# Prologue rescheduling: earlier load of sample 2's x quads on the sync queue and earlier DVE transposes of that sample around the first sample's statistics

A Trainium2 kernel in raw Bass, reviewed for correctness before it was run.

## The reference

~~~python
import numpy as np
import jax
import jax.numpy as jnp
def _softmax(x, axis=-1):
    return jax.nn.softmax(x, axis=axis)
def _gelu(x):
    return jax.nn.gelu(x, approximate=True)
def _silu(x):
    return jax.nn.silu(x)
def _sigmoid(x):
    return jax.nn.sigmoid(x)
def _layernorm(x, axis=-1, eps=1e-05):
    m = jnp.mean(x, axis=axis, keepdims=True)
    v = jnp.var(x, axis=axis, keepdims=True)
    return (x - m) / jnp.sqrt(v + eps)
def _scatter_add(tgt, idx, src, axis=0):
    return tgt.at[idx].add(src)
def _segment_sum(src, seg, n):
    return jax.ops.segment_sum(src, seg, n)
kernel_name = 'mk_cond_resid_d2_seqx_r2_25264b'
def setup_inputs(seed: int=0):
    np.random.seed(seed)
    _w = jnp.asarray
    def _rec_inputs():
        import jax
        import jax.numpy as jnp
        _rk = jax.random.key(seed)
        x = -7.109e-05 + 0.9999 * jax.random.normal(jax.random.fold_in(_rk, 1), (32, 512, 512), jnp.float32)
        _lenS = 512 - jax.random.randint(jax.random.fold_in(_rk, 7), (32,), 0, max(1, 512 // 4) + 1, jnp.int32)
        _lenS2 = 512 - jax.random.randint(jax.random.fold_in(_rk, 8), (32,), 0, max(1, 512 // 4) + 1, jnp.int32)
        itok_B_0_8 = jax.random.randint(jax.random.fold_in(_rk, 11), (32,), 0, 9, jnp.int32)
        itok_B_0_30 = jax.random.randint(jax.random.fold_in(_rk, 12), (32,), 0, 31, jnp.int32)
        return (x, itok_B_0_8, itok_B_0_30)
    x, itok_B_0_8, itok_B_0_30 = _rec_inputs()
    def _L0_cond_setup():
        import jax, jax.numpy as jnp
        import numpy as np
        LN_EPS = 1e-05
        key = jax.random.key(seed)
        ks = jax.random.split(key, 8)
        B, S, H, A, L = (32, 1024, 512, 128, 10)
        return {'hidden_states': jax.random.normal(ks[0], (B, S, H), dtype=jnp.float32), 'language_ids': jax.random.randint(ks[1], (B,), 0, L, dtype=jnp.int64), 'W1': jax.random.normal(ks[2], (L, H, A), dtype=jnp.float32) * (1.0 / np.sqrt(H)), 'b1': jnp.zeros((L, A), dtype=jnp.float32), 'W2': jax.random.normal(ks[3], (L, A, H), dtype=jnp.float32) * (1.0 / np.sqrt(A)), 'b2': jnp.zeros((L, H), dtype=jnp.float32), 'gamma': jnp.ones((L, H), dtype=jnp.float32), 'beta': jnp.zeros((L, H), dtype=jnp.float32)}
    _L0_cond_all = _L0_cond_setup()
    _L0_cond_in = {k: v for k, v in _L0_cond_all.items() if k in ('W1', 'b1', 'W2', 'b2', 'gamma', 'beta')}
    del _L0_cond_all
    def _L1_cond_setup():
        import jax, jax.numpy as jnp
        import numpy as np
        C, I, O = (32, 512, 512)
        B, T = (64, 256)
        key = jax.random.key(seed)
        kx, kc, kw, kb = jax.random.split(key, 4)
        x = jax.random.normal(kx, (B, T, I), dtype=jnp.float32)
        cat_ids = jax.random.randint(kc, (B,), 0, C)
        W = 0.02 * jax.random.normal(kw, (C, I, O), dtype=jnp.float32)
        b = jnp.zeros((C, O), dtype=jnp.float32)
        return {'x': x, 'cat_ids': cat_ids, 'W': W, 'b': b}
    _L1_cond_all = _L1_cond_setup()
    _L1_cond_in = {k: v for k, v in _L1_cond_all.items() if k in ('W', 'b')}
    del _L1_cond_all
    return {'x': x, 'itok_B_0_8': itok_B_0_8, 'itok_B_0_30': itok_B_0_30, 'L0_cond_W1': _L0_cond_in['W1'], 'L0_cond_b1': _L0_cond_in['b1'], 'L0_cond_W2': _L0_cond_in['W2'], 'L0_cond_b2': _L0_cond_in['b2'], 'L0_cond_gamma': _L0_cond_in['gamma'], 'L0_cond_beta': _L0_cond_in['beta'], 'L1_cond_W': _L1_cond_in['W'], 'L1_cond_b': _L1_cond_in['b']}
def reference(x, itok_B_0_8, itok_B_0_30, L0_cond_W1, L0_cond_b1, L0_cond_W2, L0_cond_b2, L0_cond_gamma, L0_cond_beta, L1_cond_W, L1_cond_b):
    import jax
    import jax.numpy as jnp
    def _L0_cond_ref(hidden_states, language_ids, W1, b1, W2, b2, gamma, beta):
        import jax, jax.numpy as jnp
        import numpy as np
        LN_EPS = 1e-05
        w1 = W1[language_ids]
        w2 = W2[language_ids]
        h = jnp.einsum('bsh,bha->bsa', hidden_states, w1) + b1[language_ids][:, None, :]
        h = jax.nn.relu(h)
        adapted = jnp.einsum('bsa,bah->bsh', h, w2) + b2[language_ids][:, None, :]
        x = hidden_states + adapted
        mean = jnp.mean(x, axis=-1, keepdims=True)
        var = jnp.mean(jnp.square(x - mean), axis=-1, keepdims=True)
        normed = (x - mean) * jax.lax.rsqrt(var + LN_EPS)
        return normed * gamma[language_ids][:, None, :] + beta[language_ids][:, None, :]
    def _L1_cond_ref(x, cat_ids, W, b):
        import jax, jax.numpy as jnp
        import numpy as np
        C, I, O = (32, 512, 512)
        B, T = (64, 256)
        selected_W = W[cat_ids]
        selected_b = b[cat_ids]
        if x.ndim == 2:
            return jnp.einsum('bi,bio->bo', x, selected_W) + selected_b
        return jnp.einsum('bti,bio->bto', x, selected_W) + selected_b[:, None, :]
    x = x + _L0_cond_ref(x, itok_B_0_8, L0_cond_W1, L0_cond_b1, L0_cond_W2, L0_cond_b2, L0_cond_gamma, L0_cond_beta)
    x = x + _L1_cond_ref(x, itok_B_0_30, L1_cond_W, L1_cond_b)
    return x
_drawn_inputs = setup_inputs
def setup_inputs(seed=0):
    import zlib
    import numpy as np
    out = dict(_drawn_inputs(seed))
    spreads = {'L0_cond_b1': (0.0, 0.1),
     'L0_cond_b2': (0.0, 0.1),
     'L0_cond_gamma': (1.0, 0.2),
     'L0_cond_beta': (0.0, 0.1),
     'L1_cond_b': (0.0, 0.1)}
    factors = {}
    for name, (base, spread) in spreads.items():
        noise = np.random.default_rng([zlib.crc32(name.encode()), seed]).standard_normal(out[name].shape)
        drawn = base * np.exp(spread * noise) if base else spread * noise
        out[name] = jnp.asarray(drawn.astype(out[name].dtype))
    for name, factor in factors.items():
        out[name] = (out[name] * factor).astype(out[name].dtype)
    return out
~~~

## The kernel before

This version passed the check below.

Parts that the change does not touch are left out, as marked.

~~~python
import concourse.bass as bass
from concourse import mybir
from contextlib import ExitStack
ROUND = 6
class Step:
    def __init__(self, h, p):
        self.h, self.p = h, p
        self.b, self.x = p % 2, p % 3
    def sample(self, back):
        return ROUND * self.h + (self.p - back)
    def pairs(self, back):
        return ROUND // 2 * self.h + (self.p - back) // 2
    def count(self, per, back, more):
        return (ROUND * per) * self.h + (per * (self.p - back) + more)
    def since(self, k):
        return ROUND * self.h + self.p >= k if isinstance(self.h, int) else k <= 2 + ROUND
    def last(self, s):
        return isinstance(self.h, int) and ROUND * self.h + self.p == s
def adapter_then_conditional_linear(nc, x, lang_ids, cat_ids, W1, b1, W2, b2, gamma, beta, W, b, out):
    F32 = mybir.dt.float32
    F32R = mybir.dt.float32r
    I32 = mybir.dt.int32
    ALU = mybir.AluOpType
    ACT = mybir.ActivationFunctionType
    S, T, H = x.shape
    L, _, A = W1.shape
    G = W.shape[0]
    P = 128
    NT = T // P
    NC = H // P
    NP = 2 * NC + 1
    NS = 3
    EPS = 1e-5
    assert A == P and NT == 4 and NC == 4 and S % ROUND == 2 and S > 2 * ROUND
    NQ, SQ = 4, 32
    NB = T // SQ
    x_rows = x.rearrange("s (t p) h -> s p t h", p=P)
    x_quads = x.rearrange("s (b j) (q f) -> s q j b f", j=SQ, q=NQ)
    out_rows = out.rearrange("s (t p) h -> s p t h", p=P)
    w1_rows = W1.rearrange("l (p c) a -> l p c a", p=P)
# ... lines 41 to 44 left out
    with ctx:
        def sb(name, shape, dt=F32):
            return ctx.enter_context(nc.sbuf_tensor(name, shape, dt))
        def bank(name):
            return ctx.enter_context(nc.psum_tensor(name, [P, 512], F32))
        def sem(name):
            return ctx.enter_context(nc.semaphore(name))
# ... lines 52 to 110 left out
        rows_in = sem("rows_in")
        first_x_in = [sem(f"first_x_in{t}") for t in range(NT - 1)]
        first_b1_in = [sem(f"first_b1_in{i}") for i in range(2)]
        xq_in = [sem(f"xq_in{i}") for i in range(2)]
        x_in = [sem(f"x_in{i}") for i in range(2)]
        w1_in = [sem(f"w1_in{i}") for i in range(2)]
        w2_in = [sem(f"w2_in{i}") for i in range(2)]
        b2_in = [sem(f"b2_in{i}") for i in range(2)]
        params_in = [sem(f"params_in{i}") for i in range(2)]
        w_in = [sem(f"w_in{i}") for i in range(2)]
        b_in = [sem(f"b_in{i}") for i in range(2)]
        stored = [sem(f"stored{i}") for i in range(2)]
        table_turned = sem("table_turned")
        first_xT_turned = sem("first_xT_turned")
        up_done = sem("up_done")
        down_done = sem("down_done")
        nT_done = sem("nT_done")
        linear_done = sem("linear_done")
        w2_hi_done = sem("w2_hi_done")
        norm_done = sem("norm_done")
        x1_hi_done = sem("x1_hi_done")
        w_hi_done = sem("w_hi_done")
        relu_done = sem("relu_done")
        h_hi_done = sem("h_hi_done")
        sq_done = sem("sq_done")
        std_done = sem("std_done")
        zeros_done = sem("zeros_done")
        table_done = sem("table_done")
        xT_done = sem("xT_done")
        x1_done = sem("x1_done")
        x1_lo_done = sem("x1_lo_done")
        h_lo_done = sem("h_lo_done")
        y_done = sem("y_done")
        mean_done = sem("mean_done")
        stat_done = sem("stat_done")
        rstd_only_done = sem("rstd_only_done")
        rstd_done = sem("rstd_done")
        out_done = sem("out_done")
        ident_done = sem("ident_done")
        w2_lo_done = sem("w2_lo_done")
        first_w2_lo_done = sem("first_w2_lo_done")
        diag_done = sem("diag_done")
        x_b2_done = sem("x_b2_done")
        w_lo_done = sem("w_lo_done")
        w1_hi_done = sem("w1_hi_done")
        xs_hi_done = sem("xs_hi_done")
        w1_lo_done = sem("w1_lo_done")
        xs_lo_done = sem("xs_lo_done")
        OUT_CREDIT = 2
        STORE_CREDIT = 16
        block = ctx.enter_context(nc.Block())
        @block.sync
        def _(sp):
            def sample_id(which, s, count):
                return sp.value_load(ids[0:1, which, bass.ds(s, 1)], min_val=0, max_val=count - 1)
            def load_x_quads(s, p, quads=(0, 1)):
                for n in quads:
                    sp.dma_start(x_quad[p][quad(n), :, :],
                                 x_quads[bass.ds(s, 1), n].rearrange("o j b f -> j (o b) f")
                                 ).then_inc(xq_in[p], 16)
            def load_x(s, p):
                sp.dma_start(x_tok[p][:, :, :], x_rows[bass.ds(s, 1)].rearrange("o p t h -> p (o t) h")
                             ).then_inc(x_in[p], 16)
            def load_w1(lang, p):
                sp.dma_start(w1_raw[p][:, :, :], w1_rows[bass.ds(lang, 1)].rearrange("o p c a -> p (o c) a")
                             ).then_inc(w1_in[p], 16)
            def load_w2(lang, p):
                sp.dma_start(w2_raw[p][:, :], W2[bass.ds(lang, 1)].rearrange("o a h -> (o a) h")
                             ).then_inc(w2_in[p], 16)
            def load_b2(lang, p):
                sp.dma_start(b2_bc[p][:, :], b2[bass.ds(lang, 1)].to_broadcast([P, H])
                             ).then_inc(b2_in[p], 16)
            def load_params(lang, p):
                sp.dma_start(params[p][:, :], param_table[:, bass.ds(lang, 1), :].rearrange("p o n -> p (o n)")
                             ).then_inc(params_in[p], 16)
            def load_w(g, p):
                sp.dma_start(w_raw[p][:, :, :], w_rows[bass.ds(g, 1)].rearrange("o p c h -> p (o c) h")
                             ).then_inc(w_in[p], 16)
            def load_b(g, p):
                sp.dma_start(b_bc[p][:, :], b[bass.ds(g, 1)].to_broadcast([P, H])).then_inc(b_in[p], 16)
            def store(k, back, half, lo=0, hi=2):
                sp.wait_ge(out_done, k.count(NT, back, 2 * half + hi + OUT_CREDIT))
                dst = out_rows[bass.ds(k.sample(back), 1)].rearrange("o p t h -> p (o t) h")
                sp.dma_start(dst[:, 2 * half + lo:2 * half + hi, :], out_half[half][:, lo:hi, :]
                             ).then_inc(stored[half], 16)
            def step(h, p, quads=True, loads=True, w_load=True, turn=True, linear=True):
                k = Step(h, p)
                p, q = k.b, 1 - k.b
                if loads:
                    lang = sample_id(0, k.sample(-1), L)
                if w_load:
                    cat_w = sample_id(1, k.sample(0), G)
                if turn:
                    cat_b = sample_id(1, k.sample(1), G)
                if quads:
                    sp.wait_ge(xT_done, k.count(NC, 0, NC))
                    load_x_quads(k.sample(-2), p)
                if loads:
                    sp.wait_ge(sq_done, k.count(NT, 0, 0))
                    load_w1(lang, q)
                    load_w2(lang, q)
                if w_load:
                    if k.since(2):
                        sp.wait_ge(w_lo_done, k.count(NC, 1, 0))
                    load_w(cat_w, p)
                if loads:
                    load_b2(lang, q)
                    load_x(k.sample(-1), q)
                if turn:
                    if k.since(2):
                        sp.wait_ge(out_done, k.count(NT, 2, OUT_CREDIT))
                    load_b(cat_b, q)
                if linear:
                    store(k, 2, 0)
                if loads:
                    sp.wait_ge(x1_lo_done, k.count(NC, 0, 0))
                    load_params(lang, q)
                if linear:
                    store(k, 2, 1)
            sp.dma_start(ids[0:1, 0, :], lang_ids.rearrange("(o s) -> o s", o=1)).then_inc(lang_in, 16)
            sp.dma_start(x_tok[0][:, 0, :], x_rows[0, :, 0, :]).then_inc(first_x_in[0], 16)
            sp.dma_start(x_tok[0][:, 2, :], x_rows[0, :, 2, :]).then_inc(first_x_in[2], 16)
            sp.dma_start(ids[0:1, 1, :], cat_ids.rearrange("(o s) -> o s", o=1)).then_inc(cat_in, 16)
            sp.wait_ge(lang_in, 16)
            lang0 = sample_id(0, 0, L)
            load_w1(lang0, 0)
            load_b2(lang0, 0)
            load_w2(lang0, 0)
            sp.dma_start(params[0][:, 2 * NC:NP], b1[bass.ds(lang0, 1)].rearrange("o a -> a o")
                         ).then_inc(first_b1_in[0], 16)
            load_x(1, 1)
            lang1 = sample_id(0, 1, L)
            load_b2(lang1, 1)
            load_w1(lang1, 1)
            load_w2(lang1, 1)
            sp.wait_ge(cat_in, 16)
            load_w(sample_id(1, 0, G), 0)
            sp.dma_start(params[1][:, 2 * NC:NP], b1[bass.ds(lang1, 1)].rearrange("o a -> a o")
                         ).then_inc(first_b1_in[1], 16)
            load_x_quads(2, 0, range(NQ))
            sp.wait_ge(table_done, 1)
            for lang, p in ((lang0, 0), (lang1, 1)):
                sp.dma_start(params[p][:, 0:2 * NC],
                             param_table[:, bass.ds(lang, 1), 0:2 * NC].rearrange("p o n -> p (o n)")
                             ).then_inc(params_in[p], 16)
            step(0, 1, linear=False)
            for p in range(2, 2 + ROUND):
                step(0, p)
            with sp.Fori(1, S // ROUND - 1) as h:
                for p in range(2, 2 + ROUND):
                    step(h, p)
            for p in range(2, 2 + ROUND):
                s = S - ROUND + p - 2
                step(S // ROUND - 1, p, quads=s + 2 < S, loads=s + 1 < S)
            step(S // ROUND, 2, quads=False, loads=False, w_load=False)
            last = Step(S // ROUND, 3)
            store(last, 2, 0)
            store(last, 2, 1, 0, 1)
            for half in range(2):
                sp.wait_ge(out_done, last.count(NT, 2, NT + half + OUT_CREDIT))
                sp.dma_start(out_rows[S - 1, :, NT - 1, last_columns(half)], out_half[1][:, 1, last_columns(half)]
                             ).then_inc(stored[1], 16)
            sp.wait_ge(stored[0], 16 * S + STORE_CREDIT)
            sp.wait_ge(stored[1], 16 * (S + 2) + STORE_CREDIT)
        @block.gpsimd
        def _(pool):
            pool.dma_start(param_rows[:, 0, :], gamma).then_inc(rows_in, 16)
            pool.dma_start(param_rows[:, 1, :], beta).then_inc(rows_in, 16)
            pool.dma_start(param_rows[:, 2, 0:A], b1).then_inc(rows_in, 16)
            pool.memset(ident[:, :], 0.0).then_inc(ident_done, 1)
            pool.memset(eps[:, :], EPS).then_inc(ident_done, 1)
            pool.wait_ge(ident_done, 2)
            pool.affine_select(out=ident[:, :], in_=ident[:, :], compare_op=ALU.not_equal, fill=1.0,
                               base=0, pattern=[[-1, P]], channel_multiplier=1).then_inc(ident_done, 1)
            def low_w2(p, count):
                pool.wait_ge(w2_hi_done, count)
                pool.tensor_tensor(w2_lo[p][:, :], w2_raw[p][:, :], w2_hi[p][:, :].bitcast(F32),
                                   ALU.subtract).then_inc(w2_lo_done, 1)
            def low_w1(k):
                pool.wait_ge(w1_hi_done, k.count(1, 2, 0))
                pool.tensor_tensor(w1_lo[:, :, :], w1_raw[1 - k.b][:, 0:NS, :], w1_hi[:, :, :].bitcast(F32),
                                   ALU.subtract).then_inc(w1_lo_done, 1)
            def low_xs(k):
                pool.wait_ge(xs_hi_done, k.count(1, 2, 0))
                pool.tensor_tensor(xs_lo[:, :, :], xT[(k.x + 1) % 3][:, 0:NS, :], xs_hi[:, :, :].bitcast(F32),
                                   ALU.subtract).then_inc(xs_lo_done, 1)
            def step(h, p, adapter=True, turn=True, follow=True):
                k = Step(h, p)
                p, q = k.b, 1 - k.b
                def plus_identity():
                    pool.wait_ge(w_in[q], 16 * k.pairs(1) + 16)
                    raw = w_raw[q][:, :, :]
                    blocks = bass.AP(raw.tensor, raw.offset, [[NC * H, P], [H + 1, NC], [NC, P]])
                    pool.tensor_tensor(blocks, blocks,
                                       ident[:, :].rearrange("p (o n) -> p o n", o=1).to_broadcast([P, NC, P]),
                                       ALU.add).then_inc(diag_done, 1)
                def plus_b2(t):
                    if t == 0:
                        pool.wait_ge(x_in[p], 16 * k.pairs(0) + 16)
                        pool.wait_ge(b2_in[p], 16 * k.pairs(0) + 16)
                        if not k.since(2):
                            pool.wait_ge(first_xT_turned, k.count(NC, 0, NC))
                    pool.tensor_tensor(x_tok[p][:, t, :], x_tok[p][:, t, :], b2_bc[p][:, :],
                                       ALU.add).then_inc(x_b2_done, 1)
                def plus_b2_pair(t):
                    if t == 0:
                        pool.wait_ge(x_in[p], 16 * k.pairs(0) + 16)
                        pool.wait_ge(b2_in[p], 16 * k.pairs(0) + 16)
                    pair = x_tok[p][:, t:t + 2, :]
                    pool.tensor_tensor(pair, pair, b2_bc[p][:, :].rearrange("p (o h) -> p o h", o=1
                                       ).to_broadcast([P, 2, H]), ALU.add).then_inc(x_b2_done, 2)
                def low_w_pair(c):
                    pool.wait_ge(w_hi_done, k.count(2, 1, c // 2 + 1))
                    pool.tensor_tensor(w_lo[q][:, c:c + 2, :], w_raw[q][:, c:c + 2, :],
                                       w_hi[q][:, c:c + 2, :].bitcast(F32), ALU.subtract).then_inc(w_lo_done, 2)
                def low_w(c):
                    if c % 2 == 0:
                        pool.wait_ge(w_hi_done, k.count(2, 1, c // 2 + 1))
                    pool.tensor_tensor(w_lo[q][:, c, :], w_raw[q][:, c, :],
                                       w_hi[q][:, c, :].bitcast(F32), ALU.subtract).then_inc(w_lo_done, 1)
                if not k.since(2):
                    plus_b2(0)
                    plus_b2(1)
                    if turn:
                        low_w2(1, 2)
                    plus_b2(2)
                    plus_b2(3)
                    if turn:
                        plus_identity()
                        for c in range(NC):
                            low_w(c)
                else:
                    if turn:
                        plus_identity()
                    if adapter:
                        plus_b2_pair(0)
                    if turn:
                        low_w_pair(0)
                    if adapter:
                        plus_b2_pair(2)
                    if turn:
                        low_w_pair(2)
                if follow:
                    low_w2(q, k.count(1, -1, 1))
                    if k.since(3):
                        low_w1(k)
                        low_xs(k)
            pool.wait_ge(ident_done, 3)
            step(0, 0, turn=False, follow=False)
            step(0, 1)
            for p in range(2, 2 + ROUND):
                step(0, p)
            with pool.Fori(1, S // ROUND - 1) as h:
                for p in range(2, 2 + ROUND):
                    step(h, p)
            for p in range(2, 2 + ROUND):
                step(S // ROUND - 1, p, follow=S - ROUND + p - 1 < S)
            step(S // ROUND, 2, adapter=False, follow=False)
        @block.scalar
        def _(act):
            def high_w2(p, pairs, k=None):
                act.wait_ge(w2_in[p], 16 * pairs + 16)
                if k is not None and k.since(1):
                    act.wait_ge(down_done, k.count(NT, 0, 0))
                act.activation(w2_hi[p][:, :], w2_raw[p][:, :], ACT.Copy).then_inc(w2_hi_done, 1)
            def high_w2_of_next(k):
                high_w2(1 - k.b, k.pairs(-1), k)
            def normalise(k, t):
                if t == 0:
                    act.wait_ge(rstd_done, k.count(1, 0, 0))
                    if k.since(2):
                        act.wait_ge(nT_done, k.count(NC, 1, 0))
                dst, src = norm[:, t, :], y[:, t, :]
                if by_chunk(k):
                    dst, src = (dst.rearrange("p (c f) -> p c f", c=NC), src.rearrange("p (f c) -> p c f", c=NC))
# ... lines 386 to 426 left out
            def step(h, p, adapter=True, follow=True):
# ... lines 428 to 454 left out
                if adapter:
                    square(k, 3)
                    deviation(k)
            def load_x_quads(s, p):
                for n in (2, 3):
                    act.dma_start(x_quad[p][quad(n), :, :],
                                  x_quads[bass.ds(s, 1), n].rearrange("o j b f -> j (o b) f")
                                  ).then_inc(xq_in[p], 16)
            def load_next_x_quads(k):
                act.wait_ge(xT_done, k.count(NC, 0, NC))
                load_x_quads(k.sample(-2), k.b)
            act.dma_start(x_tok[0][:, 1, :], x_rows[0, :, 1, :]).then_inc(first_x_in[1], 16)
            act.dma_start(x_tok[0][:, 3, :], x_rows[0, :, 3, :]).then_inc(x_in[0], 16)
# ... lines 468 to 497 left out
            high_w2_of_next(k1)
            load_next_x_quads(k1)
            for p in range(2, 2 + ROUND):
                step(0, p)
            with act.Fori(1, S // ROUND - 1) as h:
                for p in range(2, 2 + ROUND):
                    step(h, p)
            for p in range(2, 2 + ROUND):
                step(S // ROUND - 1, p, follow=S - ROUND + p - 1 < S)
            step(S // ROUND, 2, adapter=False, follow=False)
        @block.vector
        def _(dve):
            STATS = 5
            dve.memset(zeros[:, :], 0.0).then_inc(zeros_done, 1)
            dve.memset(spare[:, 0:1], 0.0).then_inc(out_done, OUT_CREDIT)
            for half in range(2):
                dve.memset(spare[:, 1 + half:2 + half], 0.0).then_inc(stored[half], STORE_CREDIT)
            def copy_table():
                dve.wait_ge(table_turned, 1)
                dve.tensor_copy(param_table[:, :, :], d_bank[1][:, 0:NP * L].rearrange("p (n l) -> p l n", l=L)
                                ).then_inc(table_done, 1)
            def turn_next_x(k, c):
                if c == 0:
                    dve.wait_ge(xq_in[1 - k.b], 16 * NQ * k.pairs(-1))
                dve.transpose(xT[(k.x + 1) % 3][:, c, :].rearrange("p (b j) -> p b j", j=SQ),
                              x_quad[1 - k.b][:, :, c::NC]).then_inc(xT_done, 1)
            def low_h(k):
                dve.wait_ge(h_hi_done, k.count(1, 0, 1))
                dve.tensor_tensor(hT_lo[:, :], up_bank(k)[:, :], hT_hi[:, :].bitcast(F32),
                                  ALU.subtract).then_inc(h_lo_done, 1)
            def y_tile(k, t):
                dve.wait_ge(down_done, k.count(NT, 0, t + 1))
                dve.wait_ge(x_b2_done, k.count(NT, 0, t + 1))
                if k.since(1) and not k.since(2):
                    dve.wait_ge(norm_done, t + 1)
                dve.scalar_tensor_tensor(y[:, t, :], down_bank(t)[:, :], 1.0, x_tok[k.b][:, t, :],
                                         ALU.mult, ALU.add, accum_out=y_sum[:, t:t + 1]
                                         ).then_inc(y_done, 1)
            def mean(k, t):
                dve.wait_ge(y_done, k.count(NT, 0, t + 1))
                dve.tensor_scalar(neg_mean[:, t:t + 1], y_sum[:, t:t + 1], -1.0 / H, None, ALU.mult
                                  ).then_inc(mean_done, 1)
            def y_pair(k, i):
                if i == 0 and k.since(2):
                    dve.wait_ge(norm_done, k.count(NT, 0, 0))
                y_tile(k, 2 * i)
                y_tile(k, 2 * i + 1)
                mean(k, 2 * i)
                mean(k, 2 * i + 1)
            def variance(k):
                dve.tensor_scalar(neg_mean_copy, y_sum[:, :], -1.0 / H, None, ALU.mult).then_inc(stat_done, 1)
                dve.wait_ge(sq_done, k.count(NT, 0, NT))
                dve.tensor_scalar(var_eps, sq_sum[:, :], 1.0 / H, EPS, ALU.mult, ALU.add).then_inc(stat_done, 1)
            def inverse_deviation(k):
                dve.wait_ge(std_done, k.count(1, 0, 1))
                dve.reciprocal(r0[:, :], std[:, :]).then_inc(stat_done, 1)
                dve.wait_ge(stat_done, k.count(STATS, 0, 3))
                dve.scalar_tensor_tensor(newton, r0[:, :], -0.5, var_eps, ALU.mult, ALU.mult).then_inc(stat_done, 1)
                dve.wait_ge(stat_done, k.count(STATS, 0, 4))
                dve.tensor_tensor(newton2, newton, r0[:, :], ALU.mult).then_inc(stat_done, 1)
                dve.wait_ge(stat_done, k.count(STATS, 0, 5))
                dve.scalar_tensor_tensor(rstd[:, :], newton2, 1.5, r0[:, :], ALU.add, ALU.mult
                                         ).then_inc(rstd_only_done, 1)
                dve.wait_ge(rstd_only_done, k.count(1, 0, 1))
                dve.tensor_tensor(neg_mean_rstd[:, :], neg_mean_copy, rstd[:, :], ALU.mult
                                         ).then_inc(rstd_done, 1)
            def x1(k, c):
                q = 1 - k.b
                if c == 0:
                    dve.wait_ge(params_in[q], 16 * k.pairs(1) + 16)
                dve.wait_ge(nT_done, k.count(NC, 1, c + 1))
                dve.scalar_tensor_tensor(norm_bank(k, c)[:, :], norm_bank(k, c)[:, :], params[q][:, c:c + 1],
                                         xT[(k.x + 2) % 3][:, c, :], ALU.mult, ALU.add).then_inc(x1_done, 1)
            def low_x1(k, c):
                q = 1 - k.b
                dve.wait_ge(x1_hi_done, k.count(NC, 1, c + 1))
                dve.scalar_tensor_tensor(x1T_lo[q][:, c, :], norm_bank(k, c)[:, :],
                                         params[q][:, NC + c:NC + c + 1], x1T_hi[q][:, c, :].bitcast(F32),
                                         ALU.add, ALU.subtract).then_inc(x1_lo_done, 1)
            def output(k, t):
                dve.wait_ge(linear_done, k.count(NT, 2, t + 1))
                if t == 0:
                    dve.wait_ge(b_in[k.b], 16 * k.pairs(2) + 16)
                if t % 2 == 0:
                    dve.wait_ge(stored[t // 2], k.count(16, 2, STORE_CREDIT))
                dve.tensor_tensor(out_half[t // 2][:, t % 2, :], o_bank[t % 2][:, :], b_bc[k.b][:, :],
                                  ALU.add).then_inc(out_done, 1)
            def step(h, p, adapter=True, follow=True):
                k = Step(h, p)
                if k.last(2):
                    output(k, 0)
                    output(k, 1)
                    turn_next_x(k, 0)
                    turn_next_x(k, 1)
                    low_h(k)
                    x1(k, 0)
                else:
                    if follow:
                        turn_next_x(k, 0)
                        turn_next_x(k, 1)
                    output(k, 0)
                    if follow:
                        turn_next_x(k, 2)
                        turn_next_x(k, 3)
                    output(k, 1)
                    x1(k, 0)
                    if adapter:
                        low_h(k)
                x1(k, 1)
                low_x1(k, 0)
                low_x1(k, 1)
                output(k, 2)
                if adapter:
                    y_pair(k, 0)
                    y_pair(k, 1)
                x1(k, 2)
                x1(k, 3)
                low_x1(k, 2)
                low_x1(k, 3)
                output(k, 3)
                if adapter:
                    variance(k)
                    inverse_deviation(k)
                if k.last(2):
                    turn_next_x(k, 2)
                    turn_next_x(k, 3)
            k0, k1 = Step(0, 0), Step(0, 1)
            copy_table()
            dve.wait_ge(w2_hi_done, 1)
            dve.tensor_tensor(w2_lo[0][:, :], w2_raw[0][:, :], w2_hi[0][:, :].bitcast(F32), ALU.subtract
                              ).then_inc(first_w2_lo_done, 1)
            low_h(k0)
            for t in range(NT):
                y_tile(k0, t)
                mean(k0, t)
            variance(k0)
            inverse_deviation(k0)
            turn_next_x(k1, 0)
            low_h(k1)
            turn_next_x(k1, 1)
            y_pair(k1, 0)
            y_pair(k1, 1)
            x1(k1, 0)
            x1(k1, 1)
            low_x1(k1, 0)
            low_x1(k1, 1)
            x1(k1, 2)
            x1(k1, 3)
            low_x1(k1, 2)
            low_x1(k1, 3)
            variance(k1)
            inverse_deviation(k1)
            turn_next_x(k1, 2)
            turn_next_x(k1, 3)
            for p in range(2, 2 + ROUND):
                step(0, p)
            with dve.Fori(1, S // ROUND - 1) as h:
                for p in range(2, 2 + ROUND):
                    step(h, p)
            for p in range(2, 2 + ROUND):
                step(S // ROUND - 1, p, follow=S - ROUND + p - 1 < S)
            step(S // ROUND, 2, adapter=False, follow=False)
            k = Step(S // ROUND, 3)
            for t in range(NT - 1):
                output(k, t)
            for half in range(2):
                dve.wait_ge(linear_done, k.count(NT, 2, NT + half))
                dve.tensor_tensor(out_half[1][:, 1, last_columns(half)], last_bank(half)[:, 0:H // 2],
                                  b_bc[k.b][:, last_columns(half)], ALU.add).then_inc(out_done, 1)
        @block.tensor
        def _(pe):
            def split_product(acc, lhs_hi, lhs_lo, rhs_hi, rhs_lo, first, last):
                pe.matmul(acc, lhs_hi, rhs_hi, start=first, stop=False)
                pe.matmul(acc, lhs_hi, rhs_lo, start=False, stop=False)
                return pe.matmul(acc, lhs_lo, rhs_hi, start=False, stop=last)
            def keep_clock(count, idle_bank=n_bank[1]):
                for _ in range(count):
                    pe.matmul(idle_bank[:, 0:P], zeros[:, :], zeros[:, :], start=True, stop=True)
            def turn_norm(k, c):
                if c == 0:
                    pe.wait_ge(norm_done, k.count(NT, 0, 0))
                if k.since(2):
                    pe.wait_ge(x1_lo_done, k.count(NC, 1, c - 1))
                elif c >= 2:
                    pe.wait_ge(y_done, NT + c)
                for t in range(NT):
                    ins = pe.transpose(norm_bank(k, c)[:, t * P:(t + 1) * P],
                                       norm[:, t, c * P:(c + 1) * P] if by_chunk(k) else norm[:, t, c::NC],
                                       ident[:, :])
                ins.then_inc(nT_done, 1)
            def up_in_float32(k, first, end):
                if first == 0:
                    pe.wait_ge(w1_in[k.b], 16 * k.pairs(0) + 16)
                    if k.since(2):
                        pe.wait_ge(y_done, k.count(NT, 0, 0))
                for c in range(first, end):
                    pe.wait_ge(xT_done, k.count(NC, 0, c + 1))
                    ins = pe.matmul(up_bank(k)[:, :], w1_raw[k.b][:, c, :], xT[k.x][:, c, :],
                                    start=c == 0, stop=c == NC - 1)
                if end == NC:
                    ins.then_inc(up_done, 1)
            def up(k):
                acc = up_bank(k)[:, :]
                pe.wait_ge(w1_in[k.b], 16 * k.pairs(0) + 16)
                pe.wait_ge(y_done, k.count(NT, 0, 0))
                for c in range(NS, NC):
                    pe.wait_ge(xT_done, k.count(NC, 0, c + 1))
                    pe.matmul(acc, w1_raw[k.b][:, c, :], xT[k.x][:, c, :], start=c == NS, stop=False)
                pe.wait_ge(w1_lo_done, k.count(1, 3, 0))
                pe.wait_ge(xs_lo_done, k.count(1, 4, 1))
                for c in range(NS):
                    ins = split_product(acc, w1_hi[:, c, :], w1_lo[:, c, :], xs_hi[:, c, :], xs_lo[:, c, :],
                                        False, c == NS - 1)
                ins.then_inc(up_done, 1)
            def down(k):
                pe.wait_ge(h_lo_done, k.count(1, 0, 1))
                if k.since(1):
                    pe.wait_ge(w2_lo_done, k.count(1, 0, 0))
                else:
                    pe.wait_ge(first_w2_lo_done, 1)
                for t in range(NT):
                    tokens = slice(t * P, (t + 1) * P)
                    split_product(down_bank(t)[:, :], hT_hi[:, tokens], hT_lo[:, tokens],
                                  w2_hi[k.b][:, :], w2_lo[k.b][:, :], True, True).then_inc(down_done, 1)
            def linear_tile(k, t):
                p = k.b
                pe.wait_ge(out_done, k.count(NT, 2, t - 1 + OUT_CREDIT))
                tokens = slice(t * P, (t + 1) * P)
                for c in range(NC):
                    if t == 0:
                        pe.wait_ge(w_lo_done, k.count(NC, 2, c + 1))
                        pe.wait_ge(x1_lo_done, k.count(NC, 2, c + 1))
                    ins = split_product(o_bank[t % 2][:, :], x1T_hi[p][:, c, tokens], x1T_lo[p][:, c, tokens],
                                        w_hi[p][:, c, :], w_lo[p][:, c, :], c == 0, c == NC - 1)
                ins.then_inc(linear_done, 1)
            def first_linear_pair(k):
                for t in range(2):
                    pe.wait_ge(out_done, k.count(NT, 2, t - 1 + OUT_CREDIT))
                for c in range(NC):
                    pe.wait_ge(w_lo_done, k.count(NC, 2, c + 1))
                    pe.wait_ge(x1_lo_done, k.count(NC, 2, c + 1))
                    for t in range(2):
                        tokens = slice(t * P, (t + 1) * P)
                        ins = split_product(o_bank[t][:, :], x1T_hi[k.b][:, c, tokens], x1T_lo[k.b][:, c, tokens],
                                            w_hi[k.b][:, c, :], w_lo[k.b][:, c, :], c == 0, c == NC - 1)
                        if c == NC - 1:
                            ins.then_inc(linear_done, 1)
            def step(h, p):
                k = Step(h, p)
                if k.last(2):
                    first_linear_pair(k)
                else:
                    linear_tile(k, 0)
                    linear_tile(k, 1)
                if k.last(2):
                    up_in_float32(k, 2, NC)
                elif k.last(3):
                    up_in_float32(k, 0, NC)
                else:
                    up(k)
                turn_norm(k, 0)
                turn_norm(k, 1)
                linear_tile(k, 2)
                down(k)
                turn_norm(k, 2)
                turn_norm(k, 3)
                linear_tile(k, 3)
            k0, k1 = Step(0, 0), Step(0, 1)
            def turn_first_x():
                for t in range(NT):
                    pe.wait_ge(first_x_in[t] if t < NT - 1 else x_in[0], 16)
                    for c in range(NC):
                        ins = pe.transpose(first_xT_bank(c)[:, t * P:(t + 1) * P], x_tok[0][:, t, c::NC], ident[:, :])
                        if t == NT - 1:
                            ins.then_inc(first_xT_turned, 1)
# ... lines 773 to 826 left out
_INS = ["x", "itok_B_0_8", "itok_B_0_30", "L0_cond_W1", "L0_cond_b1", "L0_cond_W2", "L0_cond_b2",
        "L0_cond_gamma", "L0_cond_beta", "L1_cond_W", "L1_cond_b"]
def kernel(**inputs):
# ... lines 830 to 835 left out
    for name in _INS:
        a = _np.ascontiguousarray(inputs[name])
        arrays[f"in_{name}"] = a
        args.append(nc.dram_tensor(f"in_{name}", a.shape, _mybir.dt.from_np(a.dtype), kind="ExternalInput").ap())
    shape = inputs["x"].shape
    args.append(nc.dram_tensor("out", shape, _mybir.dt.float32, kind="ExternalOutput").ap())
# ... lines 842 to 845 left out
~~~

## The change

The change shortens the pipeline's prologue. The sync engine queues sample 2's quad loads ahead of the wait for the category ids and the first linear weight, so the data arrives sooner. The vector engine then turns chunk 0 of sample 2 while ScalarE computes the squares of sample 0, and turns chunk 1 before it needs the high half of sample 1's hidden layer. Both transposes fill slots in which DVE would otherwise wait.

~~~diff
--- before.py
+++ after.py
@@ -242,13 +242,13 @@
             lang1 = sample_id(0, 1, L)
             load_b2(lang1, 1)
             load_w1(lang1, 1)
             load_w2(lang1, 1)
+            load_x_quads(2, 0, range(NQ))
             sp.wait_ge(cat_in, 16)
             load_w(sample_id(1, 0, G), 0)
             sp.dma_start(params[1][:, 2 * NC:NP], b1[bass.ds(lang1, 1)].rearrange("o a -> a o")
                          ).then_inc(first_b1_in[1], 16)
-            load_x_quads(2, 0, range(NQ))
             sp.wait_ge(table_done, 1)
             for lang, p in ((lang0, 0), (lang1, 1)):
                 sp.dma_start(params[p][:, 0:2 * NC],
                              param_table[:, bass.ds(lang, 1), 0:2 * NC].rearrange("p o n -> p (o n)")
@@ -629,13 +629,13 @@
             low_h(k0)
             for t in range(NT):
                 y_tile(k0, t)
                 mean(k0, t)
+            turn_next_x(k1, 0)
             variance(k0)
             inverse_deviation(k0)
-            turn_next_x(k1, 0)
+            turn_next_x(k1, 1)
             low_h(k1)
-            turn_next_x(k1, 1)
             y_pair(k1, 0)
             y_pair(k1, 1)
             x1(k1, 0)
             x1(k1, 1)
~~~

## The check

The check is the build for the chip, then a run in the instruction-level simulator with its race detector on. The run must end, and the outputs must be finite and agree with the reference within bounds. The ways it can end:

A. it passes
B. a data race: two accesses to the same memory (SBUF, PSUM or DRAM) that nothing orders, a PSUM bank conflict among them
C. a semaphore race: a wait that different increments can meet, or an increment or clear that is not ordered with a wait and can change what the wait sees
D. deadlock or hang: instructions wait on each other for ever, whether the build finds the cycle, the simulator stops, or the run times out
E. NaN or inf turns up in an output or on the way
F. wrong values: finite, but they differ from the reference by more than the check allows
G. a read of memory that was never written or still holds another tile's data, or an access out of bounds
H. the build refuses the kernel: no space, an operand or instruction that the hardware rules do not allow, or a check of the builder such as low-precision accumulation
I. the chip stops the program with an error

## The review, before the run

**Sync queue.** `load_x_quads(2, 0, range(NQ))` now precedes `sp.wait_ge(cat_in, 16)`. This is the first write to `x_quad[0]`, and `cat_in` protected nothing there. No register is involved, since the sample index is the constant 2. The four DMAs bring `xq_in[0]` to 64. `turn_next_x(k1, 0)` waits for `16 * NQ * k.pairs(-1)` = 64·1, which is the full count. The next loads into `x_quad[0]` (sample 4) wait for `xT_done` >= 12, after all four transposes. Safe.

**Deadlock.** Before the quads, SP waits only on `lang_in`. DVE's new earlier wait on `xq_in[0]` therefore depends on nothing that DVE does later. Safe.

**DVE data.** `turn_next_x(k1, c)` writes `xT[2]`. `x1(k1, c)` reads `xT[(1+2)%3]` = `xT[0]`, and samples 0 and 1 use `xT[0]` and `xT[1]`. `variance(k0)` reads `y_sum`, already guarded by the `y_done` wait in `mean(k0, 3)`. The `stat_done` counts (3, 4, 5) do not change, because the transposes increment only `xT_done`. Safe.

**Consumers of sample 2.** `up_in_float32` for sample 2 waits for `xT_done` of 9 to 12, chunk by chunk. DVE still turns the chunks in order 0, 1, 2, 3. Safe.

**`xT_done` across engines.** This place deserves the least trust. PE's wait is `pe.wait_ge(xT_done, k.count(NC, 0, c + 1))`: values 1 to 4 for sample 0 and 5 to 8 for sample 1. The DVE prologue is fully visible and holds no copy for these samples; its first increment of `xT_done` is `turn_next_x(k1, 0)`. Pool and SP contain none, and Pool cannot read PSUM. The first eight increments must therefore come from ScalarE, copying `first_xT_bank` in the part left out. DVE supplies 9 to 12.

The numbering holds only if DVE's ninth increment is ordered after ScalarE's eighth. Otherwise seven copies plus one transpose also make 8. PE could then start chunk 3 of sample 1 on an unwritten `xT[1]`, and the SP wait for 8 loses its meaning too.

In the old order, `inverse_deviation(k0)` stood in front, and its `dve.wait_ge(std_done, ...)` put DVE behind ScalarE's `deviation(k0)`. Copies of sample 1 issued earlier on ScalarE were covered.

In the new order, chunk 0 is turned before `variance(k0)`, so neither `sq_done` >= 4 nor `std_done` >= 1 has been waited for. What DVE has seen includes:
- `h_hi_done` >= 1, which places ScalarE only past sample 0's high hidden half;
- `down_done` >= 4, which places PE past `down(k0)`;
- `x_b2_done` >= 4, whose Pool side required `first_xT_turned` >= 4, sample 0 only.

None of these visibly covers ScalarE's copies of sample 1. The natural slot for them is after sample 0's hidden half and before its squares, while PE runs `down(k0)`. `load_x(1, 1)` is issued behind sample 0's weights, so copying earlier would stall the first sample. PE would cover them only if it finished `up` for sample 1 before `down(k0)`, which is unlikely.

The `xq_in[0]` wait does not help, because it orders DVE only against DMAs. Likely timing (ScalarE finishing first) is not ordering either. The code elsewhere keeps `first_w2_lo_done` apart from `w2_lo_done` where DVE and Pool produce the same kind of value, so mixed producers on one semaphore need care.

Moving `turn_next_x(k1, 1)` ahead of `low_h(k1)` is milder: it still follows `inverse_deviation(k0)`, where the old chunk 0 stood.

**Numerics, shapes and space.** The operations and allocations are identical, so a build refusal or a NaN is improbable. What remains open is the hidden ScalarE and PE prologue order, which alone could restore the edge.

Chances: A 0.30, B 0.08, C 0.56, D 0.01, E 0.01, F 0.01, G 0.02, H 0.005, I 0.005.

Forecast: C

## The result

The version failed with a semaphore race.

~~~text
SemaphoreRace: DVE (I-3179) increments semaphore 142:xT_done from 8 to 9 and is not ordered after SP (I-170)'s wait for it >= 8, which can be met by Activation (I-2036) (incremented it to 5), Activation (I-2038) (incremented it to 6), Activation (I-2040) (incremented it to 7), Activation (I-2042) (incremented it to 8) and also by Activation (I-2036) (incremented it to 5), Activation (I-2038) (incremented it to 6), Activation (I-2040) (incremented it to 7) and this update: on hardware the wait may pass after either.
~~~

## The repair

A later version passed the same check. Against the failing version:

~~~diff
--- before.py
+++ after.py
@@ -624,18 +624,19 @@
             k0, k1 = Step(0, 0), Step(0, 1)
             copy_table()
             dve.wait_ge(w2_hi_done, 1)
             dve.tensor_tensor(w2_lo[0][:, :], w2_raw[0][:, :], w2_hi[0][:, :].bitcast(F32), ALU.subtract
                               ).then_inc(first_w2_lo_done, 1)
             low_h(k0)
             for t in range(NT):
                 y_tile(k0, t)
                 mean(k0, t)
+            dve.wait_ge(xT_done, 2 * NC)
             turn_next_x(k1, 0)
             variance(k0)
             inverse_deviation(k0)
             turn_next_x(k1, 1)
             low_h(k1)
             y_pair(k1, 0)
             y_pair(k1, 1)
             x1(k1, 0)
             x1(k1, 1)
~~~

## Why

`xT_done` has two producers in the prologue. The DVE code is printed in full, and its first increment of `xT_done` is the one in `turn_next_x(k1, 0)`. The tool message shows that increments 5 to 8 are made by ScalarE (Activation I-2036 to I-2042). The printed code contains no others for sample 1, so the ScalarE lines lie in the part left out.

The waiter can be identified. The SP block is printed whole, and only `step(0, 1, linear=False)` gives a wait for 8. There `sp.wait_ge(xT_done, k.count(NC, 0, NC))` is 24·0 + 4·1 + 4 = 8. It stands before `load_x_quads(k.sample(-2), p)`, which loads sample 3 into `x_quad[1]`. The wait is meant to say that all eight ScalarE copies are done.

In the version before, DVE ran `variance(k0)` and `inverse_deviation(k0)` ahead of `turn_next_x(k1, 0)`. The second contains `dve.wait_ge(std_done, k.count(1, 0, 1))`. By its name ScalarE's `deviation(k)` signals `std_done`, although its body is not printed. That version passed, which fits sample 1's copies coming earlier in ScalarE's order, although those lines are not printed. The edge was a side effect: nothing in the printed code says that it guarded the numbering of `xT_done`.

The change moves `turn_next_x(k1, 0)` in front of `variance(k0)`. DVE has then seen `h_hi_done` >= 1, `down_done` >= 4 and `x_b2_done` >= 4, which cover sample 0, and the `xq_in[0]` wait, which covers DMAs only. None orders DVE after ScalarE's increments 5 to 8. So 4 + 4 copies make 8, and 4 + 3 copies + 1 transpose also make 8. The message lists these two ways. In the simulated run the DVE increment happened to be the ninth ("from 8 to 9"), so the checker objects to the missing order and not to an early pass that it observed.

The repair adds one line, `dve.wait_ge(xT_done, 2 * NC)`, before the transpose. 2·4 = 8, and DVE has made no increment by then, so only ScalarE's eight can meet this wait. DVE's first increment is now always the ninth. SP's wait may still pass at 8 or at a higher value, but in either case all eight copies are done. That is a real order between the engines, so the line cures the fault and does not merely silence the check. It also keeps the aim of the change: chunk 0 still goes before `variance(k0)`.

Two edits of the change remain in the version that passed and are not the cause. One is the earlier `load_x_quads(2, 0, range(NQ))` on SP, which changes no order among the increments of `xT_done`. The other is `turn_next_x(k1, 1)` ahead of `low_h(k1)`, which still follows `inverse_deviation(k0)`.

The evidence does not settle whether PE's wait for 8 on sample 1 would have been reported next, because the tool names one race and PE's prologue is left out. It does not show either what the added wait costs in time.

## On a chip

The fault is real on a chip in principle: the Trainium skill's architecture page says the engines run in parallel and synchronise only through semaphores, and the message says that "on hardware the wait may pass after either". If PE's prologue, which is left out, calls the printed `up_in_float32` for sample 1, a wait for 8 that passes early would let a matmul read chunk 3 of sample 1's `xT` before it is written and could give wrong values; whether SP's early pass does harm is not shown, because the layout of `x_quad[1]` is left out. The simulated run had ScalarE finish first, so how often a chip would meet the bad order is not shown.

## The review in hindsight

The review named the fault and chose the right letter. The deciding step was to ask who produces each value of `xT_done`. With DVE's first increment fixed at `turn_next_x(k1, 0)`, it attributed the first eight to ScalarE and then listed what DVE had waited for at the new position. "Otherwise seven copies plus one transpose also make 8" is the arithmetic of the tool's message.

It also saw that the old order rested on the `std_done` wait inside `inverse_deviation(k0)`, and that the `xq_in[0]` wait orders DVE against DMAs only. It cleared the SP move and called the move of the second transpose milder, and the repaired version keeps both.

It put PE's wait first as the victim and the SP wait second, while the tool named SP's. The SP wait was the firmer case, because the SP block is printed in full and `k.count(NC, 0, NC)` for `step(0, 1, linear=False)` comes to 8, whereas PE's prologue is left out. The doubt it kept was about lines not printed.

## What to carry to other kernels

When an instruction that increments a counting semaphore moves earlier, list every producer of that semaphore and, where a wait counts only the smaller values made by other engines, check that the moved increment still comes after all of them. An order that came from an unrelated wait in between, such as one on a statistic, can disappear when the instruction is moved over it. Where one engine hands the count over to another, let the new producer wait for the old producer's last value before its first increment, as `dve.wait_ge(xT_done, 2 * NC)` does here.
